# SiLU of the edge messages moved to one ScalarE activation, with the weight scaling and semaphore counts adjusted to match

A Trainium2 kernel in raw Bass, reviewed for correctness before it was run.

## The reference

~~~python
import numpy as np
import jax
import jax.numpy as jnp
def _softmax(x, axis=-1):
    return jax.nn.softmax(x, axis=axis)
def _gelu(x):
    return jax.nn.gelu(x, approximate=True)
def _silu(x):
    return jax.nn.silu(x)
def _sigmoid(x):
    return jax.nn.sigmoid(x)
def _layernorm(x, axis=-1, eps=1e-05):
    m = jnp.mean(x, axis=axis, keepdims=True)
    v = jnp.var(x, axis=axis, keepdims=True)
    return (x - m) / jnp.sqrt(v + eps)
def _scatter_add(tgt, idx, src, axis=0):
    return tgt.at[idx].add(src)
def _segment_sum(src, seg, n):
    return jax.ops.segment_sum(src, seg, n)
kernel_name = 'mk_gnn_preln_d1_gnn_r8_afa90a'
def setup_inputs(seed: int=0):
    np.random.seed(seed)
    _w = jnp.asarray
    def _rec_inputs():
        import jax
        import jax.numpy as jnp
        _gk = jax.random.key(seed)
        x = -0.0005121 + 1.001 * jax.random.normal(jax.random.fold_in(_gk, 1), (6250, 64), jnp.float32)
        _s = jax.random.randint(jax.random.fold_in(_gk, 2), (100000,), 0, 6250, jnp.int32)
        _d = jax.random.randint(jax.random.fold_in(_gk, 3), (100000,), 0, 6250, jnp.int32)
        _loop = jnp.arange(6250, dtype=jnp.int32)
        src = jnp.concatenate([_s, _d, _loop])
        dst = jnp.concatenate([_d, _s, _loop])
        _o = jnp.argsort(dst, stable=True)
        src = src[_o]
        dst = dst[_o]
        edge_attr_32 = -9.77346e-05 + 0.999888 * jax.random.normal(jax.random.fold_in(_gk, 12), (206250, 32), jnp.float32)
        return (x, src, dst, edge_attr_32)
    x, src, dst, edge_attr_32 = _rec_inputs()
    def _L0_gnn_setup():
        import jax, jax.numpy as jnp
        import numpy as np
        N_NODES = 6250
        N_EDGES = 200000
        NODE_DIM = 64
        EDGE_DIM = 32
        UNITS = 64
        def _glorot(key, shape):
            fan_in, fan_out = (shape[0], shape[1])
            lim = jnp.sqrt(6.0 / (fan_in + fan_out))
            return jax.random.uniform(key, shape, jnp.float32, -lim, lim)
        key = jax.random.key(seed)
        ks = jax.random.split(key, 16)
        msg_in = 2 * NODE_DIM + EDGE_DIM
        upd_in = NODE_DIM + UNITS
        return {'node_features': jax.random.normal(ks[0], (N_NODES, NODE_DIM), jnp.float32), 'edge_features': jax.random.normal(ks[1], (N_EDGES, EDGE_DIM), jnp.float32), 'senders': jax.random.randint(ks[2], (N_EDGES,), 0, N_NODES, jnp.int32), 'receivers': jnp.sort(jax.random.randint(ks[3], (N_EDGES,), 0, N_NODES, jnp.int32)), 'W1': _glorot(ks[4], (msg_in, UNITS)), 'b1': jnp.zeros((UNITS,), jnp.float32), 'W2': _glorot(ks[5], (UNITS, UNITS)), 'b2': jnp.zeros((UNITS,), jnp.float32), 'Wa1': _glorot(ks[6], (msg_in, UNITS)), 'ba1': jnp.zeros((UNITS,), jnp.float32), 'Wa2': _glorot(ks[7], (UNITS, 1)), 'ba2': jnp.zeros((1,), jnp.float32), 'Wu1': _glorot(ks[8], (upd_in, UNITS)), 'bu1': jnp.zeros((UNITS,), jnp.float32), 'Wu2': _glorot(ks[9], (UNITS, UNITS)), 'bu2': jnp.zeros((UNITS,), jnp.float32)}
    _L0_gnn_all = _L0_gnn_setup()
    _L0_gnn_in = {k: v for k, v in _L0_gnn_all.items() if k in ('W1', 'b1', 'W2', 'b2', 'Wa1', 'ba1', 'Wa2', 'ba2', 'Wu1', 'bu1', 'Wu2', 'bu2')}
    del _L0_gnn_all
    return {'x': x, 'src': src, 'dst': dst, 'edge_attr_32': edge_attr_32, 'L0_gnn_W1': _L0_gnn_in['W1'], 'L0_gnn_b1': _L0_gnn_in['b1'], 'L0_gnn_W2': _L0_gnn_in['W2'], 'L0_gnn_b2': _L0_gnn_in['b2'], 'L0_gnn_Wa1': _L0_gnn_in['Wa1'], 'L0_gnn_ba1': _L0_gnn_in['ba1'], 'L0_gnn_Wa2': _L0_gnn_in['Wa2'], 'L0_gnn_ba2': _L0_gnn_in['ba2'], 'L0_gnn_Wu1': _L0_gnn_in['Wu1'], 'L0_gnn_bu1': _L0_gnn_in['bu1'], 'L0_gnn_Wu2': _L0_gnn_in['Wu2'], 'L0_gnn_bu2': _L0_gnn_in['bu2']}
def reference(x, src, dst, edge_attr_32, L0_gnn_W1, L0_gnn_b1, L0_gnn_W2, L0_gnn_b2, L0_gnn_Wa1, L0_gnn_ba1, L0_gnn_Wa2, L0_gnn_ba2, L0_gnn_Wu1, L0_gnn_bu1, L0_gnn_Wu2, L0_gnn_bu2):
    import jax
    import jax.numpy as jnp
    def _L0_gnn_ref(node_features, edge_features, senders, receivers, W1, b1, W2, b2, Wa1, ba1, Wa2, ba2, Wu1, bu1, Wu2, bu2):
        import jax, jax.numpy as jnp
        import numpy as np
        N_NODES = 6250
        N_EDGES = 200000
        NODE_DIM = 64
        EDGE_DIM = 32
        UNITS = 64
        def _glorot(key, shape):
            fan_in, fan_out = (shape[0], shape[1])
            lim = jnp.sqrt(6.0 / (fan_in + fan_out))
            return jax.random.uniform(key, shape, jnp.float32, -lim, lim)
        act = jax.nn.swish
        msg_in = jnp.concatenate([node_features[senders], node_features[receivers], edge_features], axis=-1)
        messages = act(msg_in @ W1 + b1) @ W2 + b2
        att_logits = act(msg_in @ Wa1 + ba1) @ Wa2 + ba2
        att = jax.nn.softmax(att_logits, axis=0)
        messages = messages * att
        aggregated = jax.ops.segment_sum(messages, receivers, num_segments=node_features.shape[0])
        upd_in = jnp.concatenate([node_features, aggregated], axis=-1)
        return act(upd_in @ Wu1 + bu1) @ Wu2 + bu2
    h = jnp.maximum(_layernorm(x, axis=-1), 0.0)
    x = x + _L0_gnn_ref(h, edge_attr_32, src, dst, L0_gnn_W1, L0_gnn_b1, L0_gnn_W2, L0_gnn_b2, L0_gnn_Wa1, L0_gnn_ba1, L0_gnn_Wa2, L0_gnn_ba2, L0_gnn_Wu1, L0_gnn_bu1, L0_gnn_Wu2, L0_gnn_bu2)
    return x
_drawn_inputs = setup_inputs
def setup_inputs(seed=0):
    import zlib
    import numpy as np
    out = dict(_drawn_inputs(seed))
    spreads = {'L0_gnn_b1': (0.0, 2.0),
     'L0_gnn_b2': (0.0, 2.0),
     'L0_gnn_ba1': (0.0, 0.8),
     'L0_gnn_bu1': (0.0, 0.1),
     'L0_gnn_bu2': (0.0, 0.1)}
    factors = {'edge_attr_32': 8.0,
     'L0_gnn_W1': 8.0,
     'L0_gnn_W2': 8.0,
     'L0_gnn_Wa1': 8.0,
     'L0_gnn_Wa2': 8.0}
    for name, (base, spread) in spreads.items():
        noise = np.random.default_rng([zlib.crc32(name.encode()), seed]).standard_normal(out[name].shape)
        drawn = base * np.exp(spread * noise) if base else spread * noise
        out[name] = jnp.asarray(drawn.astype(out[name].dtype))
    for name, factor in factors.items():
        out[name] = (out[name] * factor).astype(out[name].dtype)
    return out
~~~

## The kernel before

This version passed the check below.

Parts that the change does not touch are left out, as marked.

~~~python
import concourse.bass as bass
from concourse import mybir
from contextlib import ExitStack
N_EDGES = 206250
EDGE_TILES = 20
F32 = mybir.dt.float32
I32 = mybir.dt.int32
ALU = mybir.AluOpType
ACT = mybir.ActivationFunctionType
AX = mybir.AxisListType
def build(nc, x, src, dst, dst_row, efT, W1, b1, W2, b2, Wa1, ba1, Wa2, ba2, Wu1, bu1, Wu2, bu2, out):
    N, D = x.shape
    DE, C = efT.shape
    U = W2.shape[0]
    E = N_EDGES
    P = 128
    H2 = 2 * U
    U1 = U + 1
    TG = EDGE_TILES
    GE = TG * P
    NG = -(-C // GE)
    LAST = NG - 1
    TQ = 4
    NQ = TG // TQ
    TL = (C - LAST * GE) // P
    DUP = C - E
    WIN = P - DE
    NT = -(-N // P)
    NP = NT * P
    LT = N - (NT - 1) * P
    NBT = 4
    NB = NT // NBT
# ... lines 33 to 35 left out
    PIECES = [(0, NT // 3), (NT // 3, 2 * NT // 3), (2 * NT // 3, NT)]
    EPS = 1e-5
    LOW = -3.0e38
    p_tab = nc.dram_tensor("p_tab", (N, H2), F32).ap()
    q_tab = nc.dram_tensor("q_tab", (N, H2), F32).ap()
    ctx = ExitStack()
    with ctx:
        def sb(name, shape, dt=F32):
            return ctx.enter_context(nc.sbuf_tensor(name, shape, dt))
        def sem(name):
            return ctx.enter_context(nc.semaphore(name))
# ... lines 47 to 113 left out
        su = flat(p_rows)[0:U1, 0:2 * NBT * P].rearrange("p (a n) -> p a n", a=2)
        thu = th[0:U, :, :, :].rearrange("p a t u -> p a (t u)")
        y = s2_all[:, 0:2 * NBT * D].rearrange("p (a t d) -> p a t d", a=2, t=NBT)
        hot_g = s2[:, 1].rearrange("p t u -> p (t u)")[:, 0:TG * P].rearrange("p (t n) -> p t n", t=TG)
        bank = [ctx.enter_context(nc.psum_tensor(f"bank{i}", [P, 512], F32)) for i in range(8)]
        ps_z = bank[0:NQ]
        ps_small = bank[5]
        ps_part = bank[6]
        ps_w = ps_small[:, 2 * P:2 * P + TG]
        iota_c = bank[7][:, 0:P]
        wa2h = bank[7][:, P:P + U]
        ps_hT = bank[0:2]
        ps_p = [[bank[2], bank[3]], [bank[4], bank[6]]]
        ps_q = [bank[4], bank[6]]
        ps_ww = bank[5]
        ps_u = bank[2:4]
        ps_y = [bank[4], bank[6]]
        (zeroed, ident_ok, const_ok, w_ld, w_ld2, first_ld, halved, low_ok, dve_step) = (
            sem(n) for n in ("zeroed", "ident_ok", "const_ok", "w_ld", "w_ld2", "first_ld", "halved", "low_ok", "dve_step"))
        xc_ok, sq_ok, std_ok, ww_done, ww_ok, scale_ok = (
            sem(n) for n in ("xc_ok", "sq_ok", "std_ok", "ww_done", "ww_ok", "scale_ok"))
        x_ld = [sem(f"x_ld{h}") for h in range(len(PIECES))]
        (base_ok, baseB_done, baseB_ok, var_ok, rstd_ok, hn_ok, hT_done, hst_ok, hT_ok, p_done, p_ok, hq_ok, q_done, q_ok) = (
            sem(n) for n in ("base_ok", "baseB_done", "baseB_ok", "var_ok", "rstd_ok", "hn_ok", "hT_done", "hst_ok", "hT_ok",
                             "p_done", "p_ok", "hq_ok", "q_done", "q_ok"))
        p_st = [sem("p_st0"), sem("p_st1")]
        q_st = [sem("q_st0"), sem("q_st1")]
        ef_ld = [sem("ef_ld0"), sem("ef_ld1")]
        src_ld = [sem("src_ld0"), sem("src_ld1")]
        dst_ld, dst_b_ld = sem("dst_ld"), sem("dst_b_ld")
        win_ld = [sem("win_ld0"), sem("win_ld1")]
        gath = [[sem(f"gath{a}{q}") for q in range(NQ)] for a in range(2)]
        (rel_ok, hot_ok, abs_ok, comb_ok) = (sem(n) for n in ("rel_ok", "hot_ok", "abs_ok", "comb_ok"))
        (z_done, z_ok, th_ok, s_ok, lg_ok, pmax_ok, maxT_done, gmax_ok, maxB_done, negm_ok) = (
            sem(n) for n in ("z_done", "z_ok", "th_ok", "s_ok", "lg_ok", "pmax_ok", "maxT_done",
                             "gmax_ok", "maxB_done", "negm_ok"))
        (w_ok, wm_ok, v_ok, part_done, acc_ok, ref_ok) = (
            sem(n) for n in ("w_ok", "wm_ok", "v_ok", "part_done", "acc_ok", "ref_ok"))
        (bad_ok, badT_done, flag_ok) = (sem(n) for n in ("bad_ok", "badT_done", "flag_ok"))
        (sums_ok, refx_ok, scaled_ok, zall_done, zall_ok, rz_ok) = (
            sem(n) for n in ("sums_ok", "refx_ok", "scaled_ok", "zall_done", "zall_ok", "rz_ok"))
        (u_done, thu_ok, su_ok, y_done, y_ok) = (
            sem(n) for n in ("u_done", "thu_ok", "su_ok", "y_done", "y_ok"))
        out_st = [sem("out_st0"), sem("out_st1")]
        (g_start, g_ld, g_gath, g_z, g_zok, g_th, g_pmax, g_maxT, g_gmax, g_maxB, g_negm, g_w, g_v, g_hot, g_part,
         g_acc, g_step) = (
            sem("g_" + n) for n in ("start", "ld", "gath", "z", "zok", "th", "pmax", "maxT", "gmax", "maxB", "negm",
                                    "w", "v", "hot", "part", "acc", "step"))
        turn = sem("turn")
        g_acc0, g_dve, g_silu, g_rel = sem("g_acc0"), sem("g_dve"), sem("g_silu"), sem("g_rel")
        def wait(eng, s, n):
            if not (isinstance(n, int) and n <= 0):
                eng.wait_ge(s, n)
# ... lines 167 to 184 left out
        def is_last(g):
            return isinstance(g, int) and g == LAST
        def following(g):
            return tuple(g + k if not isinstance(g, int) or g + k <= LAST else None for k in (1, 2))
        def tiles(g):
            return TL if is_last(g) else TG
        def per(a, g, n):
            return (g - a) * (n // 2) + n
        def stored(eng, st):
            eng.wait_ge(st[0], 16 * (NB // 2 + 1))
            eng.wait_ge(st[1], 16 * (NB // 2))
        def nodes_of(b, ahead):
            if not isinstance(b, int) or b + ahead < NB:
                return NBT
            return 1 if b + ahead == NB else 0
        def halves(t):
            return t.rearrange("p (t h u) -> p t h u", t=TQ, h=2)
        def load_src(eng, g, a, s):
            T = tiles(g)
            eng.dma_start(src_i[:, a, 0:T], src[:, bass.ds(g * TG, T)]).then_inc(s, 16)
        def load_window(eng, g, a):
            node = eng.value_load(base_i[0:1, bass.ds(g, 1)], min_val=0, max_val=N - WIN)
            eng.dma_start(q_win[0:WIN, a, :], q_tab[bass.ds(node, WIN), :]).then_inc(win_ld[a], 16)
        def load_ef(eng, g, a, s):
            T = tiles(g)
            eng.dma_start(comb[WIN:P, a, 0:T * P], efT[:, bass.ds(g * GE, T * P)]).then_inc(s, 16)
        def load_dst_b(eng, g):
            T = tiles(g)
            eng.dma_start(dst_b[:, 0:T * P], dst_row[:, bass.ds(g * GE, T * P)].broadcast_to([WIN, T * P])).then_inc(dst_b_ld, 16)
        x_t = x[0:(NT - 1) * P, :].rearrange("(t p) d -> p t d", p=P)
        p_t = p_tab[0:(NT - 1) * P, :].rearrange("(t p) d -> p t d", p=P)
        q_t = q_tab[0:(NT - 1) * P, :].rearrange("(t p) d -> p t d", p=P)
        out_t = out[0:(NT - 1) * P, :].rearrange("(t p) d -> p t d", p=P)
        WS = 16 * (2 * 2 + 9)
        block = ctx.enter_context(nc.Block())
        @block.sync
        def _(sp):
            for h, (t0, t1) in enumerate(PIECES):
                t1 = min(t1, NT - 1)
                sp.dma_start(x_sb[:, t0:t1, :], x_t[:, t0:t1, :]).then_inc(x_ld[h], 16)
            sp.wait_ge(zeroed, 1)
            sp.dma_start(x_sb[0:LT, NT - 1, :], x[(NT - 1) * P:N, :]).then_inc(x_ld[-1], 16)
# ... lines 227 to 233 left out
            for a in range(2):
                sp.dma_start(q_win[WIN:P, a, 0:U], W1[2 * D:2 * D + DE, :]).then_inc(w_ld2, 16)
                sp.dma_start(q_win[WIN:P, a, U:H2], Wa1[2 * D:2 * D + DE, :]).then_inc(w_ld2, 16)
            sp.dma_start(wa2[:], Wa2.rearrange("a b -> b a").broadcast_to([P, U])).then_inc(w_ld2, 16)
            sp.dma_start(ba2c[:], ba2[None, :].broadcast_to([P, 1])).then_inc(w_ld2, 16)
            sp.dma_start(w2e[0:U, :], W2).then_inc(w_ld2, 16)
            sp.dma_start(w2e[U:U1, :], b2[None, :]).then_inc(w_ld2, 16)
            sp.dma_start(wu1h[0:D, :], Wu1[0:D, :]).then_inc(w_ld2, 16)
            sp.dma_start(wu1h[D:D + 1, :], bu1[None, :]).then_inc(w_ld2, 16)
# ... lines 243 to 264 left out
            def load_group(g, a):
                nxt2 = following(g)[1]
                if nxt2 is not None:
                    sp.wait_ge(abs_ok, 2 * g + 4)
                    load_dst_b(sp, nxt2)
                    sp.wait_ge(z_done, (g + 1) * NQ)
                    load_ef(sp, nxt2, a, ef_ld[a])
                    load_window(sp, nxt2, a)
                    sp.wait_ge(gath[a][NQ - 1], per(a, g, 16 * TQ))
                    load_src(sp, nxt2, a, src_ld[a])
            groups(sp, load_group)
# ... lines 276 to 285 left out
        def _(pool):
# ... lines 287 to 306 left out
            def gather(g, a):
                pool.wait_ge(src_ld[a], per(a, g, 16))
                for q in range(tiles(g) // TQ):
                    if not (isinstance(g, int) and g < 2):
                        pool.wait_ge(z_ok, (g - 2) * NQ + q + 1)
                        pool.sem_inc(turn, 1)
                    for t in range(q * TQ, (q + 1) * TQ):
# ... lines 314 to 339 left out
        def _(act):
# ... lines 341 to 347 left out
            for h, (t0, t1) in enumerate(PIECES):
                act.wait_ge(xc_ok, h + 1)
                nc.scalar.activation(sq[:, t0:t1, :], xc[:, t0:t1, :], ACT.Square).then_inc(sq_ok, 1)
            act.wait_ge(var_ok, len(PIECES))
            nc.scalar.activation(stat[:, 3, :], stat[:, 0, :], ACT.Sqrt).then_inc(std_ok, 1)
            def node_rows(b, a, nt):
                n = -(-nt // 2) * P
                act.wait_ge(hT_done, b + 1)
                wait(act, p_done, b - 1)
                nc.scalar.activation(h_p[:, a, 0:n], ps_hT[a][:, 0:n], ACT.Relu).then_inc(hst_ok, 1)
                cols = hT[0:D, bass.ds(b * NBT * P, nt * P)]
# ... lines 359 to 366 left out
            def copy_h(b, a, nt):
                wait(act, q_done, b - 1)
                act.sem_inc(turn, 1)
                nc.scalar.activation(h_q[0:D, a, 0:nt * P], hT[0:D, bass.ds(b * NBT * P, nt * P)], ACT.Copy).then_inc(hq_ok, 1)
            act.wait_ge(hT_ok, NB + 1)
            batches(act, copy_h)
            HALF = [(0, 2 * TQ * P), (2 * TQ * P, TG * P)]
            def one_hot_abs(g, a, k):
                c0, c1 = HALF[k][0], min(HALF[k][1], tiles(g) * P)
                if k == 0:
                    act.wait_ge(dst_b_ld, 16 * (g + 1))
                    wait(act, z_done, (g - 1) * NQ)
                    act.sem_inc(turn, 1)
                nc.scalar.activation(comb[0:WIN, a, c0:c1], dst_b[:, c0:c1], ACT.Abs, bias=row_of[0:WIN, bass.ds(g, 1)]).then_inc(abs_ok, 1)
            def one_hot_relu(g, a, k):
                c0, c1 = HALF[k][0], min(HALF[k][1], tiles(g) * P)
                act.wait_ge(abs_ok, 2 * g + k + 1)
                nc.scalar.activation(comb[0:WIN, a, c0:c1], comb[0:WIN, a, c0:c1], ACT.Relu, scale=-1.0, bias=ones[0:WIN, 0:1]).then_inc(comb_ok, 1)
            act.wait_ge(const_ok, 6)
            act.wait_ge(rel_ok, 1)
# ... lines 387 to 390 left out
            def weights(g, a):
                act.wait_ge(negm_ok, g + 1)
                nm = neg_max[:, bass.ds(g, 1)]
                act.sem_inc(turn, 1)
                nc.scalar.activation(ps_w[:, 0:tiles(g)], lgb[:, 0:tiles(g)], ACT.Exp, bias=nm).then_inc(w_ok, 1)
                if not (isinstance(g, int) and g == 0):
                    nc.scalar.activation(fade[:, a:a + 1], neg_max[:, bass.ds(g - 1, 1)], ACT.Exp, scale=-1.0, bias=nm).then_inc(w_ok, 1)
                else:
                    nc.scalar.activation(fade[:, a:a + 1], row_no[:], ACT.Exp).then_inc(w_ok, 1)
            def group(g, a):
                nxt2 = following(g)[1]
                for q in range(tiles(g) // TQ):
                    act.wait_ge(z_ok, g * NQ + q + 1)
                    wait(act, s_ok, (g * NQ + q - 1) * 3 - 2)
                    act.sem_inc(turn, 1)
                    nc.scalar.activation(th[:, (q + a) % 2], ps_z[q][:].rearrange("p (t u) -> p t u", t=TQ), ACT.Tanh, scale=0.5).then_inc(th_ok, 1)
                    if q == 2:
                        if not (isinstance(g, int) and g == 0):
                            weights(g - 1, 1 - a)
                        if nxt2 is not None:
                            one_hot_abs(nxt2, a, 0)
                    if q == 3 and nxt2 is not None:
                        one_hot_relu(nxt2, a, 0)
                    if q == 4 and nxt2 is not None:
                        one_hot_abs(nxt2, a, 1)
                        one_hot_relu(nxt2, a, 1)
            groups(act, group)
            weights(LAST, 0)
            act.wait_ge(flag_ok, 1)
            misfit = act.value_load(flag[0:1, 0:1], min_val=0, max_val=1)
            with act.If(misfit == 1):
                def group_any(g):
                    for q in range(tiles(g) // TQ):
                        act.wait_ge(g_zok, g * NQ + q + 1)
                        wait(act, g_silu, (g * NQ + q - 1) * 3 - 2)
                        act.sem_inc(turn, 1)
                        nc.scalar.activation(th[:, q % 2], ps_z[q % 2][:].rearrange("p (t u) -> p t u", t=TQ), ACT.Tanh, scale=0.5).then_inc(g_th, 1)
                    act.wait_ge(g_negm, g + 1)
                    nc.scalar.activation(ps_w[:, 0:tiles(g)], lgb[:, 0:tiles(g)], ACT.Exp, bias=neg_max[:, 1:2]).then_inc(g_w, 1)
                    nc.scalar.activation(fade[:, 0:1], neg_max[:, 0:1], ACT.Exp, scale=-1.0, bias=neg_max[:, 1:2]).then_inc(g_w, 1)
                group_any(0)
                with act.Fori(1, LAST) as g:
                    group_any(g)
                group_any(LAST)
            act.wait_ge(sums_ok, 1)
            def fade_ref(b, a, nt):
                c = bass.ds(b * NBT * P, nt * P)
                nc.scalar.activation(ref[:, c], ref[:, c], ACT.Exp, bias=last_neg[0:U1, :]).then_inc(refx_ok, 1)
            def update(b, a, nt):
# ... lines 440 to 442 left out
                act.wait_ge(u_done, b + 1)
                wait(act, su_ok, b - 1)
                act.sem_inc(turn, 1)
                nc.scalar.activation(thu[:, a, 0:n], ps_u[a][0:U, 0:n], ACT.Tanh, scale=0.5).then_inc(thu_ok, 1)
            for b in range(2):
                fade_ref(b, b % 2, NBT)
            batches(act, update)
        @block.tensor
        def _(pe):
            pe.wait_ge(ident_ok, 1)
            pe.wait_ge(w_ld, 128)
            def transpose_rows(b, a, nt):
                pe.wait_ge(hn_ok, b + 1)
                wait(pe, hT_ok, b - 1)
                pe.sem_inc(turn, 1)
                for k in range(-(-nt // 2)):
# ... lines 459 to 461 left out
            def node_rows(b, a, nt):
                if nodes_of(b, 1):
                    transpose_rows(b + 1, 1 - a, nodes_of(b, 1))
                pe.wait_ge(hst_ok, b + 1)
                wait(pe, p_ok, b - 1)
                for t in range(nt):
                    k, rows = t // 2, slice(t % 2 * D, (t % 2 + 1) * D)
# ... lines 469 to 477 left out
            def q_rows(b, a, nt):
                pe.wait_ge(hq_ok, b + 1)
                wait(pe, q_ok, b - 1)
                for t in range(nt):
                    last = nc.tensor.matmul(ps_q[a][:, t * H2:(t + 1) * H2], h_q[:, a, t * P:(t + 1) * P], w_q[:], start=True, stop=True)
                last.then_inc(q_done, 1)
            batches(pe, q_rows)
            pe.wait_ge(baseB_ok, 1)
            pe.wait_ge(hT_ok, NB + 1)
            pe.wait_ge(q_ok, NB + 1)
            pe.wait_ge(halved, 3)
            nc.tensor.transpose(ps_ww[0:U, 0:U1], w2e[:], ident[0:U1, 0:U1]).then_inc(ww_done, 1)
            pe.wait_ge(ww_ok, 1)
            nc.tensor.matmul(ps_ww[0:U1, 0:U], w2T[:], wu1a[:], start=True, stop=True).then_inc(ww_done, 1)
            pe.wait_ge(ww_ok, 2)
            pe.wait_ge(bad_ok, 1)
            nc.tensor.transpose(ps_small[0:1, P:2 * P], bad[:, 2:3], ident[:]).then_inc(badT_done, 1)
            def zmm(g, a, q):
                if q == 0:
                    pe.wait_ge(ef_ld[a], per(a, g, 16))
                    pe.wait_ge(win_ld[a], per(a, g, 16))
                wait(pe, s_ok, ((g - 1) * NQ + q) * 3 + 1)
                if q in (0, 2):
                    pe.wait_ge(comb_ok, 2 * g + 1 + q // 2)
                for t in range(q * TQ, (q + 1) * TQ):
                    last = nc.tensor.matmul(ps_z[q][:, (t % TQ) * H2:(t % TQ + 1) * H2], comb[:, a, t * P:(t + 1) * P], q_win[:, a, :],
                                            start=True, stop=True)
                last.then_inc(z_done, 1)
            def sums(g):
                pe.wait_ge(v_ok, g + 1)
                pe.wait_ge(hot_ok, 2 * g + 2)
                wait(pe, acc_ok, g)
                T = tiles(g)
                for t in range(T):
                    last = nc.tensor.matmul(ps_part[0:U1, 0:WIN], v[:, t, :], hot[:, t * WIN:(t + 1) * WIN], start=(t == 0), stop=(t == T - 1))
                last.then_inc(part_done, 1)
            def column_max(g):
                pe.wait_ge(pmax_ok, g + 1)
                nc.tensor.transpose(ps_small[0:1, 0:P], pmax[:], ident[:]).then_inc(maxT_done, 1)
            def spread_max(g):
                pe.wait_ge(gmax_ok, g + 1)
                nc.tensor.matmul(ps_small[:, 0:1], ones[0:1, :], gmax[:], start=True, stop=True).then_inc(maxB_done, 1)
            def group(g, a):
                nxt = following(g)[0]
# ... lines 522 to 543 left out
            with pe.If(misfit == 1):
                def group_any(g):
                    pe.wait_ge(g_ld, (g + 1) * 48)
                    T = tiles(g)
                    for q in range(T // TQ):
                        wait(pe, g_zok, g * NQ + q - 1)
                        pe.sem_inc(turn, 1)
                        for t in range(q * TQ, (q + 1) * TQ):
# ... lines 552 to 573 left out
            def own_part(b, a, nt):
                wait(pe, su_ok, b - 1)
                nc.tensor.matmul(ps_u[a][0:U, 0:nt * P], wu1h[:], hT[:, bass.ds(b * NBT * P, nt * P)], start=True, stop=False)
            def aggregate(b, a, nt):
                pe.wait_ge(scaled_ok, b + 1)
                nc.tensor.matmul(ps_u[a][0:U, 0:nt * P], wws[:], acc[:, bass.ds(b * NBT * P, nt * P)], start=False, stop=True).then_inc(u_done, 1)
            def update(b, a, nt):
                pe.wait_ge(su_ok, b + 1)
                if nodes_of(b, 2):
                    own_part(b + 2, a, nodes_of(b, 2))
                    aggregate(b + 2, a, nodes_of(b, 2))
                wait(pe, y_ok, b - 1)
                for t in range(nt):
                    last = nc.tensor.matmul(ps_y[a][:, t * D:(t + 1) * D], su[:, a, t * P:(t + 1) * P], wu2e[:], start=True, stop=True)
# ... lines 588 to 595 left out
        def _(dve):
# ... lines 597 to 601 left out
            for h, (t0, t1) in enumerate(PIECES):
                ts, big = slice(t0, t1), [P, t1 - t0, D]
                dve.wait_ge(x_ld[h], 32 if t1 == NT else 16)
                chain(nc.vector.tensor_reduce(stat[:, 0, ts], x_sb[:, ts, :], AX.X, ALU.add))
                chain(nc.vector.tensor_scalar(stat[:, 1, ts], stat[:, 0, ts], 1.0 / D, None, ALU.mult))
                nc.vector.tensor_tensor(xc[:, ts, :], x_sb[:, ts, :], stat[:, 1, ts].unsqueeze(2).broadcast_to(big), ALU.subtract).then_inc(xc_ok, 1)
            for h, (t0, t1) in enumerate(PIECES):
                ts = slice(t0, t1)
                dve.wait_ge(sq_ok, h + 1)
                chain(nc.vector.tensor_reduce(stat[:, 2, ts], sq[:, ts, :], AX.X, ALU.add))
                nc.vector.tensor_scalar(stat[:, 0, ts], stat[:, 2, ts], 1.0 / D, EPS, ALU.mult, ALU.add).then_inc(var_ok, 1)
            dve.wait_ge(std_ok, 1)
            var, std, inv, t1, t2 = (stat[:, i, :] for i in (0, 3, 4, 1, 2))
# ... lines 615 to 617 left out
            chain(nc.vector.tensor_scalar(t1, t2, -0.5, 1.5, ALU.mult, ALU.add))
            nc.vector.tensor_tensor(stat[:, 5, :], inv, t1, ALU.mult).then_inc(rstd_ok, 1)
            def normalise(b, a, nt):
                wait(dve, hT_done, b - 1)
                ts = bass.ds(b * NBT, nt)
                nc.vector.tensor_tensor(hn[:, a, 0:nt, :], xc[:, ts, :], stat[:, 5, ts].unsqueeze(2).broadcast_to([P, nt, D]), ALU.mult).then_inc(hn_ok, 1)
            def node_rows(b, a, nt):
                if nodes_of(b, 2):
                    normalise(b + 2, a, nodes_of(b, 2))
                dve.wait_ge(p_done, b + 1)
                wait(dve, p_st[a], 8 * (b - a))
                for j in range(min(2, nt)):
                    last = nc.vector.tensor_copy(pr[:, a, j:nt:2, :], ps_p[a][j][:, 0:-(-nt // 2) * H2].rearrange("p (k u) -> p k u", u=H2))
# ... lines 631 to 647 left out
            CG = LAST * TG
            nc.vector.tensor_tensor(rel[:, 0:CG].rearrange("p (g t) -> p g t", t=TG), dst_i[:, 0:CG].rearrange("p (g t) -> p g t", t=TG),
                                    base[:, 0:LAST].unsqueeze(2).broadcast_to([P, LAST, TG]), ALU.subtract)
            chain(nc.vector.tensor_scalar(rel[:, CG:CG + TL], dst_i[:, CG:CG + TL], base[:, LAST:NG], None, ALU.subtract))
            dve.sem_inc(rel_ok, 1)
            nc.vector.tensor_reduce(bad[:, 0:1], rel[:], AX.X, ALU.max)
            chain(nc.vector.tensor_reduce(bad[:, 1:2], rel[:], AX.X, ALU.min))
            chain(nc.vector.tensor_scalar(bad[:, 0:1], bad[:, 0:1], float(1 - WIN), None, ALU.add))
            nc.vector.scalar_tensor_tensor(bad[:, 2:3], bad[:, 1:2], -1.0, bad[:, 0:1], ALU.mult, ALU.max).then_inc(bad_ok, 1)
            def q_rows(b, a, nt):
                dve.wait_ge(q_done, b + 1)
                wait(dve, q_st[a], 8 * (b - a))
                nc.vector.tensor_copy(qr[:, a, 0:nt, :], ps_q[a][:, 0:nt * H2]).then_inc(q_ok, 1)
            batches(dve, q_rows)
            dve.wait_ge(w_ld2, WS)
            nc.vector.tensor_scalar(wa2h, wa2[:], 0.5, None, ALU.mult).then_inc(halved, 1)
            nc.vector.tensor_scalar(w2e[0:U, :], w2e[0:U, :], 0.5, None, ALU.mult).then_inc(halved, 1)
            nc.vector.tensor_scalar(wu2e[0:U, :], wu2e[0:U, :], 0.5, None, ALU.mult).then_inc(halved, 1)
            dve.wait_ge(halved, 3)
            dve.wait_ge(ww_done, 1)
            nc.vector.tensor_copy(w2T[:], ps_ww[0:U, 0:U1]).then_inc(ww_ok, 1)
            dve.wait_ge(ww_done, 2)
            nc.vector.tensor_copy(ww[:], ps_ww[0:U1, 0:U]).then_inc(ww_ok, 1)
            nc.vector.memset(zp[:], 0.0)
            dve.wait_ge(const_ok, 6)
            dve.wait_ge(badT_done, 1)
            chain(nc.vector.tensor_reduce(bad1[:, 1:2], ps_small[0:1, P:2 * P], AX.X, ALU.max))
            chain(nc.vector.tensor_tensor(bad1[:, 2:3], bad1[:, 1:2], bad1[:, 0:1], ALU.max))
            nc.vector.tensor_scalar(flag[:], bad1[:, 2:3], 0.0, None, ALU.is_gt).then_inc(flag_ok, 1)
            chain(nc.vector.tensor_copy(iota_c, iota[:]))
            chain(nc.vector.memset(s2[:, :, :, U:U1], 1.0))
            def one_hots(g, k):
                T = tiles(g)
                t0, n = k * (T // 2), T // 2
                nc.vector.tensor_tensor(hot[:, t0 * WIN:(t0 + n) * WIN].rearrange("p (t n) -> p t n", t=n),
                                        iota_c[:, 0:WIN].unsqueeze(1).broadcast_to([P, n, WIN]),
                                        rel[:, bass.ds(g * TG + t0, n)].unsqueeze(2).broadcast_to([P, n, WIN]), ALU.is_equal).then_inc(hot_ok, 1)
            def add_part(g, a):
                node = dve.value_load(base_i[0:1, bass.ds(g, 1)], min_val=0, max_val=N - WIN)
                dve.wait_ge(part_done, g + 1)
                win = acc[:, bass.ds(node, WIN)]
                nc.vector.scalar_tensor_tensor(win, win, fade[0:U1, a:a + 1], ps_part[0:U1, 0:WIN], ALU.mult, ALU.add).then_inc(acc_ok, 1)
                nc.vector.tensor_scalar(ref[:, bass.ds(node, WIN)], ones[0:U1, 0:WIN], neg_max[0:U1, bass.ds(g, 1)], -1.0, ALU.mult, ALU.mult).then_inc(ref_ok, 1)
                nc.vector.scalar_tensor_tensor(zp[:], zp[:], fade[:, a:a + 1], wsum[:, a:a + 1], ALU.mult, ALU.add).then_inc(ref_ok, 1)
            def silu_logits(a, q, z_q, th_q, th_sem, th_count, s_sem, base_count):
                t0, t1 = q * TQ, (q + 1) * TQ
                att = s2[:, a, t0:t1, U1:U1 + U]
                both = s2[:, a, t0:t1, :].rearrange("p t (h u) -> p t h u", h=2)[:, :, :, 0:U]
                dve.wait_ge(th_sem, th_count)
                nc.vector.scalar_tensor_tensor(both, th_q, 1.0, z_q, ALU.add, ALU.mult).then_inc(s_sem, 1)
                dve.wait_ge(s_sem, base_count + 1)
                nc.vector.tensor_tensor(prod[:], att, wa2h.unsqueeze(1).broadcast_to([P, TQ, U]), ALU.mult).then_inc(s_sem, 1)
                dve.wait_ge(s_sem, base_count + 2)
                nc.vector.tensor_reduce(lg[:, t0:t1], prod[:], AX.X, ALU.add).then_inc(s_sem, 1)
            def weigh(T, a, ab):
                nc.vector.tensor_reduce(wsum[:, a:a + 1], ps_w[:, 0:T], AX.X, ALU.add)
                return nc.vector.tensor_tensor(v[:, 0:T, :], s2[:, ab, 0:T, 0:U1], ps_w[:, 0:T].unsqueeze(2).broadcast_to([P, T, U1]), ALU.mult)
            stored(dve, q_st)
            dve.wait_ge(low_ok, 2)
            def add_rows(g, a, q):
                dve.wait_ge(z_done, g * NQ + q + 1)
                dve.wait_ge(gath[a][q], per(a, g, 16 * TQ))
                nc.vector.tensor_tensor(ps_z[q][:], ps_z[q][:], p_rows[:, a, q * 512:(q + 1) * 512], ALU.add).then_inc(z_ok, 1)
            def group_max(g):
                dve.wait_ge(maxT_done, g + 1)
                nc.vector.tensor_reduce(gmax[:], ps_small[0:1, 0:P], AX.X, ALU.max).then_inc(gmax_ok, 1)
            def running_max(g):
                dve.wait_ge(maxB_done, g + 1)
                nm = neg_max[:, bass.ds(g, 1)]
                if isinstance(g, int) and g == 0:
                    nc.vector.tensor_scalar(nm, ps_small[:, 0:1], -1.0, None, ALU.mult).then_inc(negm_ok, 1)
                else:
                    nc.vector.scalar_tensor_tensor(nm, ps_small[:, 0:1], -1.0, neg_max[:, bass.ds(g - 1, 1)], ALU.mult, ALU.min).then_inc(negm_ok, 1)
            def weighted(g, a):
                T = tiles(g)
                dve.wait_ge(w_ok, 2 * g + 2)
                if is_last(g):
                    nc.vector.tensor_tensor(ps_w[:, 0:T], ps_w[:, 0:T], mask[:], ALU.mult).then_inc(wm_ok, 1)
                    dve.wait_ge(wm_ok, 1)
                weigh(T, a, a).then_inc(v_ok, 1)
            def group(g, a):
                nxt = following(g)[0]
                late = not (isinstance(g, int) and g == 0)
                T = tiles(g)
                for q in range(T // TQ):
                    if q + 1 < T // TQ:
                        add_rows(g, a, q + 1)
                    if q == 2 and late:
                        one_hots(g - 1, 1)
                    silu_logits(a, q, halves(ps_z[q][:]), halves(th[:, (q + a) % 2].rearrange("p t u -> p (t u)")), th_ok, g * NQ + q + 1, s_ok, (g * NQ + q) * 3)
                    if q == 0 and late:
                        group_max(g - 1)
                    if q == 1 and late:
                        running_max(g - 1)
                        one_hots(g - 1, 0)
                    if q == 2 and late:
                        weighted(g - 1, 1 - a)
                dve.wait_ge(s_ok, (g * NQ + T // TQ) * 3)
                nc.vector.tensor_scalar(lgb[:, 0:T], lg[:, 0:T], ba2c[:], None, ALU.add).then_inc(lg_ok, 1)
                dve.wait_ge(lg_ok, g + 1)
                nc.vector.tensor_reduce(pmax[:], lgb[:, 0:T], AX.X, ALU.max).then_inc(pmax_ok, 1)
                if nxt is not None:
                    add_rows(nxt, 1 - a, 0)
                if late:
                    add_part(g - 1, 1 - a)
            add_rows(0, 0, 0)
            groups(dve, group)
# ... lines 755 to 763 left out
            with dve.If(misfit == 1):
# ... lines 765 to 770 left out
                def group_any(g):
                    nc.vector.memset(bad[:, 0:1], 0.0).then_inc(g_start, 1)
                    k = [0]
                    per_group = NQ + 6
                    T = tiles(g)
                    def link(ins):
                        k[0] += 1
                        ins.then_inc(g_dve, 1)
                        dve.wait_ge(g_dve, g * per_group + k[0])
                    dve.wait_ge(g_gath, g * 32 * TG + 32 * T)
                    for q in range(T // TQ):
                        dve.wait_ge(g_z, g * NQ + q + 1)
                        link(nc.vector.tensor_tensor(ps_z[q % 2][:], ps_z[q % 2][:], p_rows[:, 0, q * 512:(q + 1) * 512], ALU.add))
                        nc.vector.tensor_tensor(ps_z[q % 2][:], ps_z[q % 2][:], p_rows[:, 1, q * 512:(q + 1) * 512], ALU.add).then_inc(g_zok, 1)
                        silu_logits(0, q, halves(ps_z[q % 2][:]), halves(th[:, q % 2].rearrange("p t u -> p (t u)")), g_th, g * NQ + q + 1, g_silu, (g * NQ + q) * 3)
                    dve.wait_ge(g_silu, (g * NQ + T // TQ) * 3)
                    link(nc.vector.tensor_scalar(lgb[:, 0:T], lg[:, 0:T], ba2c[:], None, ALU.add))
                    nc.vector.tensor_reduce(pmax[:], lgb[:, 0:T], AX.X, ALU.max).then_inc(g_pmax, 1)
                    dve.wait_ge(g_maxT, g + 1)
                    nc.vector.tensor_reduce(gmax[:], ps_small[0:1, 0:P], AX.X, ALU.max).then_inc(g_gmax, 1)
                    dve.wait_ge(g_maxB, g + 1)
                    nc.vector.scalar_tensor_tensor(neg_max[:, 1:2], ps_small[:, 0:1], -1.0, neg_max[:, 0:1], ALU.mult, ALU.min).then_inc(g_negm, 1)
                    dve.wait_ge(g_w, 2 * g + 2)
                    link(nc.vector.tensor_copy(neg_max[:, 0:1], neg_max[:, 1:2]))
                    if is_last(g):
                        link(nc.vector.tensor_tensor(ps_w[:, 0:T], ps_w[:, 0:T], mask[:], ALU.mult))
                    weigh(T, 0, 0).then_inc(g_v, 1)
                    dve.wait_ge(g_v, g + 1)
                    link(nc.vector.scalar_tensor_tensor(zp[:], zp[:], fade[:, 0:1], wsum[:, 0:1], ALU.mult, ALU.add))
                    link(nc.vector.tensor_scalar(acc[:], acc[:], fade[0:U1, 0:1], None, ALU.mult))
                    link(nc.vector.tensor_copy(rel_g[:, 0, 0:T], dst_g[:, 0:T]))
                    if not is_last(g):
                        link(nc.vector.memset(bad[:, 1:2], 0.0))
                        assert k[0] == per_group
                    def tile_sums(i, count):
                        nc.vector.tensor_scalar(rel_g[:, 1, 0:T], rel_g[:, 0, 0:T], tile0[:, bass.ds(i, 1)], None, ALU.subtract).then_inc(g_rel, 1)
                        dve.wait_ge(g_rel, count + 1)
                        nc.vector.tensor_tensor(hot_g[:, 0:T, :], iota_c.unsqueeze(1).broadcast_to([P, T, P]),
                                                rel_g[:, 1, 0:T].unsqueeze(2).broadcast_to([P, T, P]), ALU.is_equal).then_inc(g_hot, 1)
                        dve.wait_ge(g_part, count + 1)
                        cols = acc[:, bass.ds(i * P, P)]
                        nc.vector.tensor_tensor(cols, cols, ps_part[0:U1, 0:P], ALU.add).then_inc(g_acc, 1)
                        dve.wait_ge(g_acc, count + 1)
                    dve.sem_inc(turn, 1)
# ... lines 815 to 830 left out
            dve.wait_ge(rz_ok, 1)
            nc.vector.tensor_scalar(wws[:], ww[:], rz[0:U1, :], None, ALU.mult).then_inc(scale_ok, 1)
            def rescale(b, a, nt):
                dve.wait_ge(refx_ok, b + 1)
                c = bass.ds(b * NBT * P, nt * P)
                nc.vector.tensor_tensor(acc[:, c], acc[:, c], ref[:, c], ALU.mult).then_inc(scaled_ok, 1)
            def whole_y(b, a, nt):
                dve.wait_ge(y_done, b + 1)
                wait(dve, out_st[a], 8 * (b - a))
                nc.vector.tensor_tensor(y[:, a, 0:nt, :], ps_y[a][:, 0:nt * D].rearrange("p (t d) -> p t d", t=nt),
                                        x_sb[:, bass.ds(b * NBT, nt), :], ALU.add).then_inc(y_ok, 1)
            def update(b, a, nt):
                if nodes_of(b, 2):
                    rescale(b + 2, a, nodes_of(b, 2))
                dve.wait_ge(thu_ok, b + 1)
                wait(dve, y_done, b - 1)
                nc.vector.scalar_tensor_tensor(su[0:U, a, 0:nt * P], thu[:, a, 0:nt * P], 1.0, ps_u[a][0:U, 0:nt * P],
                                               ALU.add, ALU.mult).then_inc(su_ok, 1)
                if not (isinstance(b, int) and b == 0):
                    whole_y(b - 1, 1 - a, NBT)
# ... lines 851 to 854 left out
_INS = ["x"] + ["L0_gnn_" + n for n in ("W1", "b1", "W2", "b2", "Wa1", "ba1", "Wa2", "ba2", "Wu1", "bu1", "Wu2", "bu2")]
def kernel(**inputs):
# ... lines 857 to 859 left out
    P = 128
    GE = EDGE_TILES * P
# ... lines 862 to 875 left out
    for name in ["x", "src", "dst", "dst_row", "efT"] + _INS[1:]:
        a = np.ascontiguousarray(laid[name])
        arrays[name] = a
        args.append(nc.dram_tensor(name, a.shape, mybir.dt.from_np(a.dtype), kind="ExternalInput").ap())
    args.append(nc.dram_tensor("out", inputs["x"].shape, F32, kind="ExternalOutput").ap())
# ... lines 881 to 884 left out
~~~

## The change

The edge phase built twice the SiLU in two steps: ScalarE took Tanh of z/2, then VectorE formed (tanh + 1)·z, and halved copies of Wa2 and W2 absorbed the factor of two. ScalarE now evaluates `ACT.Silu` straight from the PSUM bank into the rows of `s2`. This removes a 512-wide VectorE pass per quarter group and the `th` handoff between the engines. Wa2 and W2 are used at full scale, and each quarter group now counts two `s_ok` steps instead of three. The node update keeps its tanh form and its halved Wu2.

~~~diff
--- before.py
+++ after.py
@@ -120,9 +120,9 @@
         ps_small = bank[5]
         ps_part = bank[6]
         ps_w = ps_small[:, 2 * P:2 * P + TG]
         iota_c = bank[7][:, 0:P]
-        wa2h = bank[7][:, P:P + U]
+        wa2c = bank[7][:, P:P + U]
         ps_hT = bank[0:2]
         ps_p = [[bank[2], bank[3]], [bank[4], bank[6]]]
         ps_q = [bank[4], bank[6]]
         ps_ww = bank[5]
@@ -143,10 +143,10 @@
         dst_ld, dst_b_ld = sem("dst_ld"), sem("dst_b_ld")
         win_ld = [sem("win_ld0"), sem("win_ld1")]
         gath = [[sem(f"gath{a}{q}") for q in range(NQ)] for a in range(2)]
         (rel_ok, hot_ok, abs_ok, comb_ok) = (sem(n) for n in ("rel_ok", "hot_ok", "abs_ok", "comb_ok"))
-        (z_done, z_ok, th_ok, s_ok, lg_ok, pmax_ok, maxT_done, gmax_ok, maxB_done, negm_ok) = (
-            sem(n) for n in ("z_done", "z_ok", "th_ok", "s_ok", "lg_ok", "pmax_ok", "maxT_done",
+        (z_done, z_ok, silu_ok, s_ok, lg_ok, pmax_ok, maxT_done, gmax_ok, maxB_done, negm_ok) = (
+            sem(n) for n in ("z_done", "z_ok", "silu_ok", "s_ok", "lg_ok", "pmax_ok", "maxT_done",
                              "gmax_ok", "maxB_done", "negm_ok"))
         (w_ok, wm_ok, v_ok, part_done, acc_ok, ref_ok) = (
             sem(n) for n in ("w_ok", "wm_ok", "v_ok", "part_done", "acc_ok", "ref_ok"))
         (bad_ok, badT_done, flag_ok) = (sem(n) for n in ("bad_ok", "badT_done", "flag_ok"))
@@ -198,8 +198,10 @@
                 return NBT
             return 1 if b + ahead == NB else 0
         def halves(t):
             return t.rearrange("p (t h u) -> p t h u", t=TQ, h=2)
+        def silu_rows(a, q):
+            return s2[:, a, q * TQ:(q + 1) * TQ, :].rearrange("p t (h u) -> p t h u", h=2)[:, :, :, 0:U]
         def load_src(eng, g, a, s):
             T = tiles(g)
             eng.dma_start(src_i[:, a, 0:T], src[:, bass.ds(g * TG, T)]).then_inc(s, 16)
         def load_window(eng, g, a):
@@ -400,11 +402,9 @@
             def group(g, a):
                 nxt2 = following(g)[1]
                 for q in range(tiles(g) // TQ):
                     act.wait_ge(z_ok, g * NQ + q + 1)
-                    wait(act, s_ok, (g * NQ + q - 1) * 3 - 2)
-                    act.sem_inc(turn, 1)
-                    nc.scalar.activation(th[:, (q + a) % 2], ps_z[q][:].rearrange("p (t u) -> p t u", t=TQ), ACT.Tanh, scale=0.5).then_inc(th_ok, 1)
+                    nc.scalar.activation(silu_rows(a, q), halves(ps_z[q][:]), ACT.Silu).then_inc(silu_ok, 1)
                     if q == 2:
                         if not (isinstance(g, int) and g == 0):
                             weights(g - 1, 1 - a)
                         if nxt2 is not None:
@@ -421,11 +421,9 @@
             with act.If(misfit == 1):
                 def group_any(g):
                     for q in range(tiles(g) // TQ):
                         act.wait_ge(g_zok, g * NQ + q + 1)
-                        wait(act, g_silu, (g * NQ + q - 1) * 3 - 2)
-                        act.sem_inc(turn, 1)
-                        nc.scalar.activation(th[:, q % 2], ps_z[q % 2][:].rearrange("p (t u) -> p t u", t=TQ), ACT.Tanh, scale=0.5).then_inc(g_th, 1)
+                        nc.scalar.activation(silu_rows(0, q), halves(ps_z[q % 2][:]), ACT.Silu).then_inc(g_th, 1)
                     act.wait_ge(g_negm, g + 1)
                     nc.scalar.activation(ps_w[:, 0:tiles(g)], lgb[:, 0:tiles(g)], ACT.Exp, bias=neg_max[:, 1:2]).then_inc(g_w, 1)
                     nc.scalar.activation(fade[:, 0:1], neg_max[:, 0:1], ACT.Exp, scale=-1.0, bias=neg_max[:, 1:2]).then_inc(g_w, 1)
                 group_any(0)
@@ -484,9 +482,9 @@
             batches(pe, q_rows)
             pe.wait_ge(baseB_ok, 1)
             pe.wait_ge(hT_ok, NB + 1)
             pe.wait_ge(q_ok, NB + 1)
-            pe.wait_ge(halved, 3)
+            pe.wait_ge(halved, 2)
             nc.tensor.transpose(ps_ww[0:U, 0:U1], w2e[:], ident[0:U1, 0:U1]).then_inc(ww_done, 1)
             pe.wait_ge(ww_ok, 1)
             nc.tensor.matmul(ps_ww[0:U1, 0:U], w2T[:], wu1a[:], start=True, stop=True).then_inc(ww_done, 1)
             pe.wait_ge(ww_ok, 2)
@@ -495,9 +493,9 @@
             def zmm(g, a, q):
                 if q == 0:
                     pe.wait_ge(ef_ld[a], per(a, g, 16))
                     pe.wait_ge(win_ld[a], per(a, g, 16))
-                wait(pe, s_ok, ((g - 1) * NQ + q) * 3 + 1)
+                wait(pe, silu_ok, (g - 1) * NQ + q + 1)
                 if q in (0, 2):
                     pe.wait_ge(comb_ok, 2 * g + 1 + q // 2)
                 for t in range(q * TQ, (q + 1) * TQ):
                     last = nc.tensor.matmul(ps_z[q][:, (t % TQ) * H2:(t % TQ + 1) * H2], comb[:, a, t * P:(t + 1) * P], q_win[:, a, :],
@@ -659,12 +657,11 @@
                 wait(dve, q_st[a], 8 * (b - a))
                 nc.vector.tensor_copy(qr[:, a, 0:nt, :], ps_q[a][:, 0:nt * H2]).then_inc(q_ok, 1)
             batches(dve, q_rows)
             dve.wait_ge(w_ld2, WS)
-            nc.vector.tensor_scalar(wa2h, wa2[:], 0.5, None, ALU.mult).then_inc(halved, 1)
-            nc.vector.tensor_scalar(w2e[0:U, :], w2e[0:U, :], 0.5, None, ALU.mult).then_inc(halved, 1)
+            nc.vector.tensor_copy(wa2c, wa2[:]).then_inc(halved, 1)
             nc.vector.tensor_scalar(wu2e[0:U, :], wu2e[0:U, :], 0.5, None, ALU.mult).then_inc(halved, 1)
-            dve.wait_ge(halved, 3)
+            dve.wait_ge(halved, 2)
             dve.wait_ge(ww_done, 1)
             nc.vector.tensor_copy(w2T[:], ps_ww[0:U, 0:U1]).then_inc(ww_ok, 1)
             dve.wait_ge(ww_done, 2)
             nc.vector.tensor_copy(ww[:], ps_ww[0:U1, 0:U]).then_inc(ww_ok, 1)
@@ -688,17 +685,14 @@
                 win = acc[:, bass.ds(node, WIN)]
                 nc.vector.scalar_tensor_tensor(win, win, fade[0:U1, a:a + 1], ps_part[0:U1, 0:WIN], ALU.mult, ALU.add).then_inc(acc_ok, 1)
                 nc.vector.tensor_scalar(ref[:, bass.ds(node, WIN)], ones[0:U1, 0:WIN], neg_max[0:U1, bass.ds(g, 1)], -1.0, ALU.mult, ALU.mult).then_inc(ref_ok, 1)
                 nc.vector.scalar_tensor_tensor(zp[:], zp[:], fade[:, a:a + 1], wsum[:, a:a + 1], ALU.mult, ALU.add).then_inc(ref_ok, 1)
-            def silu_logits(a, q, z_q, th_q, th_sem, th_count, s_sem, base_count):
+            def logits(a, q, silu_sem, silu_count, s_sem, base_count):
                 t0, t1 = q * TQ, (q + 1) * TQ
                 att = s2[:, a, t0:t1, U1:U1 + U]
-                both = s2[:, a, t0:t1, :].rearrange("p t (h u) -> p t h u", h=2)[:, :, :, 0:U]
-                dve.wait_ge(th_sem, th_count)
-                nc.vector.scalar_tensor_tensor(both, th_q, 1.0, z_q, ALU.add, ALU.mult).then_inc(s_sem, 1)
+                dve.wait_ge(silu_sem, silu_count)
+                nc.vector.tensor_tensor(prod[:], att, wa2c.unsqueeze(1).broadcast_to([P, TQ, U]), ALU.mult).then_inc(s_sem, 1)
                 dve.wait_ge(s_sem, base_count + 1)
-                nc.vector.tensor_tensor(prod[:], att, wa2h.unsqueeze(1).broadcast_to([P, TQ, U]), ALU.mult).then_inc(s_sem, 1)
-                dve.wait_ge(s_sem, base_count + 2)
                 nc.vector.tensor_reduce(lg[:, t0:t1], prod[:], AX.X, ALU.add).then_inc(s_sem, 1)
             def weigh(T, a, ab):
                 nc.vector.tensor_reduce(wsum[:, a:a + 1], ps_w[:, 0:T], AX.X, ALU.add)
                 return nc.vector.tensor_tensor(v[:, 0:T, :], s2[:, ab, 0:T, 0:U1], ps_w[:, 0:T].unsqueeze(2).broadcast_to([P, T, U1]), ALU.mult)
@@ -733,17 +727,17 @@
                     if q + 1 < T // TQ:
                         add_rows(g, a, q + 1)
                     if q == 2 and late:
                         one_hots(g - 1, 1)
-                    silu_logits(a, q, halves(ps_z[q][:]), halves(th[:, (q + a) % 2].rearrange("p t u -> p (t u)")), th_ok, g * NQ + q + 1, s_ok, (g * NQ + q) * 3)
+                    logits(a, q, silu_ok, g * NQ + q + 1, s_ok, (g * NQ + q) * 2)
                     if q == 0 and late:
                         group_max(g - 1)
                     if q == 1 and late:
                         running_max(g - 1)
                         one_hots(g - 1, 0)
                     if q == 2 and late:
                         weighted(g - 1, 1 - a)
-                dve.wait_ge(s_ok, (g * NQ + T // TQ) * 3)
+                dve.wait_ge(s_ok, (g * NQ + T // TQ) * 2)
                 nc.vector.tensor_scalar(lgb[:, 0:T], lg[:, 0:T], ba2c[:], None, ALU.add).then_inc(lg_ok, 1)
                 dve.wait_ge(lg_ok, g + 1)
                 nc.vector.tensor_reduce(pmax[:], lgb[:, 0:T], AX.X, ALU.max).then_inc(pmax_ok, 1)
                 if nxt is not None:
@@ -781,10 +775,10 @@
                     for q in range(T // TQ):
                         dve.wait_ge(g_z, g * NQ + q + 1)
                         link(nc.vector.tensor_tensor(ps_z[q % 2][:], ps_z[q % 2][:], p_rows[:, 0, q * 512:(q + 1) * 512], ALU.add))
                         nc.vector.tensor_tensor(ps_z[q % 2][:], ps_z[q % 2][:], p_rows[:, 1, q * 512:(q + 1) * 512], ALU.add).then_inc(g_zok, 1)
-                        silu_logits(0, q, halves(ps_z[q % 2][:]), halves(th[:, q % 2].rearrange("p t u -> p (t u)")), g_th, g * NQ + q + 1, g_silu, (g * NQ + q) * 3)
-                    dve.wait_ge(g_silu, (g * NQ + T // TQ) * 3)
+                        logits(0, q, g_th, g * NQ + q + 1, g_silu, (g * NQ + q) * 2)
+                    dve.wait_ge(g_silu, (g * NQ + T // TQ) * 2)
                     link(nc.vector.tensor_scalar(lgb[:, 0:T], lg[:, 0:T], ba2c[:], None, ALU.add))
                     nc.vector.tensor_reduce(pmax[:], lgb[:, 0:T], AX.X, ALU.max).then_inc(g_pmax, 1)
                     dve.wait_ge(g_maxT, g + 1)
                     nc.vector.tensor_reduce(gmax[:], ps_small[0:1, 0:P], AX.X, ALU.max).then_inc(g_gmax, 1)
~~~

## The check

The check is the build for the chip, then a run in the instruction-level simulator with its race detector on. The run must end, and the outputs must be finite and agree with the reference within bounds. The ways it can end:

A. it passes
B. a data race: two accesses to the same memory (SBUF, PSUM or DRAM) that nothing orders, a PSUM bank conflict among them
C. a semaphore race: a wait that different increments can meet, or an increment or clear that is not ordered with a wait and can change what the wait sees
D. deadlock or hang: instructions wait on each other for ever, whether the build finds the cycle, the simulator stops, or the run times out
E. NaN or inf turns up in an output or on the way
F. wrong values: finite, but they differ from the reference by more than the check allows
G. a read of memory that was never written or still holds another tile's data, or an access out of bounds
H. the build refuses the kernel: no space, an operand or instruction that the hardware rules do not allow, or a check of the builder such as low-precision accumulation
I. the chip stops the program with an error

## The review, before the run

**`s2` has a new writer (highest risk).** ScalarE now writes `s2[:, a]`; VectorE still reads it in `logits` and `weigh`.
- Read after write: `dve.wait_ge(silu_sem, silu_count)` with count g·5+q+1 matches one increment per quarter. Safe.
- Reuse: group g overwrites the rows of group g-2. Their last reader is `weighted(g-2)`, issued at q == 2 of group g-1.
- ScalarE's first write in group g waits for `z_ok` ≥ 5g+1. That increment comes from `add_rows(nxt, 1 - a, 0)`, issued after that `weighted` and after a wait on a later `s_ok`. Ordered.
- The ones column is written by a chained memset before the first `add_rows`. `silu_rows` leaves column U alone, because each half takes 0:U of 65.

**PSUM banks 0 to 4.**
- Order: PE writes, VectorE adds in place, ScalarE reads.
- PE's reuse wait `(g - 1) * NQ + q + 1` on `silu_ok` is exactly the read of the same bank in the previous group. For g = 0 it is at most 0 and is skipped.
- VectorE no longer reads z after the add, so ScalarE's completion is enough.

**PSUM banks 5 and 7.**
- Bank 5 keeps its chain `pmax_ok`, `maxT_done`, `gmax_ok`, `maxB_done`, `negm_ok`, `w_ok`. None of it used the removed ScalarE wait.
- Bank 7 (`iota_c`, `wa2c`) is touched only by VectorE in the visible code.

**Counts.**
- `s_ok` rises by 2 per quarter, with base (5g+q)·2 and group end (5g+T/4)·2. The last group has 12 tiles, so 3 quarters; g = 80 ends at 806, matching 400·2+6.
- `halved` has two increments, and both waits ask for 2. PE still learns through it that `w2e` has landed, since VectorE waits for `w_ld2` first.
- The general path uses `g_th` and `g_silu` with the same factors. Its `s2[:, 0]` reuse is ordered by `g_zok`.

**Deadlock.** PE now waits for an earlier event than before, and ScalarE has lost a wait. `weights(g-1)` at q == 2 needs `running_max` after q == 1, which needs `silu_ok` of q = 1, already issued. No cycle.

**Other ScalarE work.** `one_hot_abs` has its own `dst_b_ld` and `z_done` waits, and `weights` has `negm_ok`. The dropped `sem_inc(turn, 1)` has no visible waiter.

**Least trusted: `prod`.** It is a single buffer.
- Previously the multiply came after a wait that also covered the previous quarter's reduce.
- Now the multiply of quarter q+1 follows only the wait on `silu_ok`. That traces back to `add_rows(g, q+1)`, issued before `logits(g, q)`.
- So no semaphore shows that the reduce of quarter q has finished reading `prod` when the multiply overwrites it. From q = 3 to q = 4 the two are adjacent.
- This is a write after a read on one in-order engine. The Trainium skill's VectorE page reports the missing-wait hazard for a read after a write; here the earlier instruction streams its reads first. The multiply-to-reduce dependency still has its wait, `base_count + 1`.
- It is harmless unless the race detector demands a completed semaphore for same-engine reuse too. No visible line settles that.

**Numerics.**
- `s2` is now 1× SiLU, `wa2c` is full Wa2 and `w2e` is unscaled, with the b2 row against ones as before.
- The update still produces 2·SiLU, and `wu2e` stays halved. Consistent.
- Large |z| is harmless for SiLU.

**Operands.**
- Input and output are both [128, 4, 2, 64] fp32, the pattern the VectorE instruction used before.
- `Silu` is among the functions listed on the Trainium skill's ScalarE page. Alternating it with Exp may cost table loads but does not affect values. Simulator support is a small residual risk.

Chances: A 54, B 28, C 2, D 2, E 2, F 3, G 1, H 7, I 1.

Forecast: A.

## The result

The version failed with a data race.

~~~text
RaceCondition: Single-core race (core 0)
WRITE(prod) without proper synchronization with prior op READ(prod) which is DVE instruction #98, but this WRITE is only synchronized with DVE instructions through #97.
Prior Instruction I-2918 : DVE TensorReduce wait:S[s_ok]>=1 out=[dt.float32@lg_set:[[20, 128], [1, 4]]] in=[dt.float32@prod_set:[[256, 128], [64, 4], [1, 64]]] op=AluOpType.add axis=AxisListType.X  update:S[s_ok]++1
Current Instruction I-2923 : DVE TensorTensor wait:S[silu_ok]>=2 out=[dt.float32@prod_set:[[256, 128], [1, 256]]] in=[dt.float32@s2_set+585:[[5200, 128], [130, 4], [1, 64]], dt.float32@bank7_set+128:[[512, 128], [0, 4], [1, 64]]] op=AluOpType.mult  update:S[s_ok]++1
~~~

## The repair

A later version passed the same check. Against the failing version:

~~~diff
--- before.py
+++ after.py
@@ -84,19 +84,19 @@
         dst_b = sb("dst_b", [WIN, TG * P], I32)
         rel = sb("rel", [P, C // P])
         rel_g = sb("rel_g", [P, 2, TG])
         q_win = sb("q_win", [P, 2, H2])
         p_rows = sb("p_rows", [P, 2, TG * H2])
         hot = sb("hot", [P, TG * WIN])
         comb = sb("comb", [P, 2, TG * P])
         th = sb("th", [P, 2, TQ, H2])
         s2 = sb("s2", [P, 2, TG, 2 * U1])
-        prod = sb("prod", [P, TQ, U])
+        prod = sb("prod", [P, 2, TQ, U])
         lg = sb("lg", [P, TG])
         lgb = sb("lgb", [P, TG])
         pmax = sb("pmax", [P, 1])
         gmax = sb("gmax", [1, 1])
         neg_max = sb("neg_max", [P, NG])
         fade = sb("fade", [P, 2])
         v = sb("v", [P, TG, U1])
         acc = sb("acc", [U1, NP])
         ref = sb("ref", [U1, NP])
@@ -684,21 +684,21 @@
                 dve.wait_ge(part_done, g + 1)
                 win = acc[:, bass.ds(node, WIN)]
                 nc.vector.scalar_tensor_tensor(win, win, fade[0:U1, a:a + 1], ps_part[0:U1, 0:WIN], ALU.mult, ALU.add).then_inc(acc_ok, 1)
                 nc.vector.tensor_scalar(ref[:, bass.ds(node, WIN)], ones[0:U1, 0:WIN], neg_max[0:U1, bass.ds(g, 1)], -1.0, ALU.mult, ALU.mult).then_inc(ref_ok, 1)
                 nc.vector.scalar_tensor_tensor(zp[:], zp[:], fade[:, a:a + 1], wsum[:, a:a + 1], ALU.mult, ALU.add).then_inc(ref_ok, 1)
             def logits(a, q, silu_sem, silu_count, s_sem, base_count):
                 t0, t1 = q * TQ, (q + 1) * TQ
                 att = s2[:, a, t0:t1, U1:U1 + U]
                 dve.wait_ge(silu_sem, silu_count)
-                nc.vector.tensor_tensor(prod[:], att, wa2c.unsqueeze(1).broadcast_to([P, TQ, U]), ALU.mult).then_inc(s_sem, 1)
+                nc.vector.tensor_tensor(prod[:, q % 2], att, wa2c.unsqueeze(1).broadcast_to([P, TQ, U]), ALU.mult).then_inc(s_sem, 1)
                 dve.wait_ge(s_sem, base_count + 1)
-                nc.vector.tensor_reduce(lg[:, t0:t1], prod[:], AX.X, ALU.add).then_inc(s_sem, 1)
+                nc.vector.tensor_reduce(lg[:, t0:t1], prod[:, q % 2], AX.X, ALU.add).then_inc(s_sem, 1)
             def weigh(T, a, ab):
                 nc.vector.tensor_reduce(wsum[:, a:a + 1], ps_w[:, 0:T], AX.X, ALU.add)
                 return nc.vector.tensor_tensor(v[:, 0:T, :], s2[:, ab, 0:T, 0:U1], ps_w[:, 0:T].unsqueeze(2).broadcast_to([P, T, U1]), ALU.mult)
             stored(dve, q_st)
             dve.wait_ge(low_ok, 2)
             def add_rows(g, a, q):
                 dve.wait_ge(z_done, g * NQ + q + 1)
                 dve.wait_ge(gath[a][q], per(a, g, 16 * TQ))
                 nc.vector.tensor_tensor(ps_z[q][:], ps_z[q][:], p_rows[:, a, q * 512:(q + 1) * 512], ALU.add).then_inc(z_ok, 1)
~~~

## Which parts matter

Each of these was run through the same check:

- only the part of the repair at lines 93 to 93 (from `prod = sb("prod", [P, TQ, U])`) of the failing version: was refused by the build ("AssertionError: tensor_tensor free size mismatch: AP[0] has 512 elements per partition, AP[1] has 256 elements per partition /   line 748, in _: groups(dve, group) /   line 168, in groups: body(0, 0)")
- only the part of the repair at lines 693 to 695 (from `nc.vector.tensor_tensor(prod[:], att, wa2c.unsqueeze(1).broadcast_to([`) of the failing version: was refused by the build ("AssertionError: tensor_tensor free size mismatch: AP[0] has 64 elements per partition, AP[1] has 256 elements per partition /   line 748, in _: groups(dve, group) /   line 168, in groups: body(0, 0)")

## Why

**The fault.** `prod` is a single buffer that VectorE writes and reads once per quarter. These lines of `logits` leave its reuse without a semaphore:

- `dve.wait_ge(silu_sem, silu_count)`
- `nc.vector.tensor_tensor(prod[:], att, ...).then_inc(s_sem, 1)`
- `dve.wait_ge(s_sem, base_count + 1)`
- `nc.vector.tensor_reduce(lg[:, t0:t1], prod[:], AX.X, ALU.add).then_inc(s_sem, 1)`

**Which trips the tool names.** The prior reduce waits for `s_ok` >= 1. With `base_count` = (g·5+q)·2, that is g = 0, q = 0. The current multiply waits for `silu_ok` >= 2. With g·5+q+1 = 2, that is g = 0, q = 1.

**What the second multiply knows.**
- VectorE's program order here is: `add_rows(0, 0, 0)`, `add_rows(0, 0, 1)`, multiply 0, reduce 0, `add_rows(0, 0, 2)`, multiply 1.
- `silu_ok` = 2 comes from ScalarE's activation of quarter 1, which waited for `z_ok` >= 2. That increment belongs to `add_rows(0, 0, 1)`, issued before multiply 0 and reduce 0.
- The latest VectorE instruction known to be complete is multiply 0, through the wait `base_count + 1` = 1. This fits the tool's "through #97", with reduce 0 as #98.
- `add_rows(0, 0, 2)` lies between, but its waits are on `z_done` and `gath`. Neither depends on reduce 0.

Within a group, every step from quarter q to q+1 has the same shape: `silu_ok` for q+1 leads back to `add_rows(g, a, q + 1)`, issued before reduce q.

**Why the old code was ordered.** Each quarter began with a `scalar_tensor_tensor` that incremented `s_ok`, and the multiply waited for 3·(g·5+q)+1. Reaching that count needs all three increments of the previous quarter, its reduce among them. Moving the SiLU to ScalarE removed that instruction and its wait. The wait had guarded `s2`, and it had also guarded `prod`.

**The repair.** `prod = sb("prod", [P, 2, TQ, U])` gives two halves, and multiply and reduce both use `prod[:, q % 2]`.

- Multiply q+1 now writes the other half, so it no longer conflicts with reduce q.
- Multiply q+2 reuses the half of q. Before it, in quarter q+1, VectorE waited for `s_ok` >= 2·(g·5+q+1)+1. Reduce q makes the count 2·(g·5+q+1), so that wait covers it.
- Quarter 4 and the next group's quarter 0 share half 0. They are ordered by `dve.wait_ge(s_ok, (g * NQ + T // TQ) * 2)` at the group's end.
- The general path has the same group-end wait on `g_silu`.

This is a cure: the conflicting accesses fall on different bytes, and waits already present order each later reuse.

**Parts.** Neither part builds alone. The declaration alone gives 512 elements against 256, and the indexing alone gives 64 against 256. The two parts are one change, and the repair shown has no unrelated lines.

**Not run.** Keeping one buffer and adding `dve.wait_ge(s_sem, base_count)` before the multiply should order the pair too, at the price of waiting for each reduce.

**Not settled.** The run stopped at the first race, so the later quarters are argued from the code. Whether the general path of the failing version would also have been reported is not shown. Its `link` wait on the first add of quarter q+1, issued after reduce q, may already cover that reduce.

## On a chip

Not settled by anything shown. Both accesses are VectorE instructions in one queue, and the Trainium skill's VectorE page measures stale data only for a read after a write without a semaphore, not for a write after a read. If multiply q+1 did overtake the reads of reduce q, the attention logits would be silently wrong, most plausibly from q = 3 to q = 4, where only a wait lies between the two.

## The review in hindsight

The review named the cause and chose another letter. It picked `prod` as the least trusted place, traced `silu_ok` back to `add_rows(g, q+1)`, and concluded that "no semaphore shows that the reduce of quarter q has finished reading `prod`". It then dismissed this as "a write after a read on one in-order engine" and forecast A with 28 on B.

The step that went wrong is "the earlier instruction streams its reads first". No page or line supports it as an ordering that the detector accepts, and the check defines a race as two accesses that nothing orders.

"No visible line settles that" holds as written, but the code leaned one way: the lines shown of the passing version gave no precedent for VectorE reusing these buffers after its own reads on program order alone. The reuse of `prod` was covered by the cumulative `s_ok` count, that of `lg` by `dve.wait_ge(lg_ok, g + 1)`, and that of `lgb`, after VectorE's own read, by the route through `pmax_ok` and `maxT_done`. The change made `prod` the exception among them.

It also noted, rightly, that from q = 3 to q = 4 the two are adjacent. Its argument was stated for any quarter and already applied at q = 0 to q = 1 of the first group, where the tool stopped.

## What to carry to other kernels

When an instruction is moved to another engine, list every hazard that its semaphore increment and wait had covered, not only those on its own operands. A cumulative count can guard a scratch buffer that the moved instruction never touched. Here the race detector reported a write after a read that only program order within one engine's queue separated, so for this check program order was not enough: follow each wait back to the last instruction of that engine it proves complete. With two halves, check the reuse two trips later and the step across the group boundary.
